# A change to a kernel

A Trainium2 kernel in raw Bass. Each change is traced through the code before it is run; then its result is given, and at the end why.

## The inputs

From the reference program:

~~~python
kernel_name = 'mk_early_fusion_embed_d4_tok_img256_r4_62a28f'
~~~

The reference program's inputs, by name, type and shape:

~~~text
x: float32 [4, 64, 64, 1]
x_txt: int32 [4, 512]
L0_tok_p_w: float32 [32, 3]
L0_tok_p_b: float32 [32]
L0_tok_fw: float32 [4, 2, 32, 32, 12, 12, 2]
L0_tok_w1_w: float32 [4, 32, 32]
L0_tok_w1_b: float32 [4, 32]
L0_tok_w2_w: float32 [4, 32, 32]
L0_tok_w2_b: float32 [4, 32]
L0_tok_q1_w: float32 [4, 32]
L0_tok_q1_b: float32 [4]
L0_tok_q2_w: float32 [1, 4]
L0_tok_q2_b: float32 [1]
L0_txt_turns: float32 [50257, 4]
L0_txt_poly_coeffs: float32 [4, 5, 64]
L0_attn_ln1_g: float32 [64]
L0_attn_ln1_b: float32 [64]
L0_attn_qkv_w: float32 [64, 192]
L0_attn_qkv_b: float32 [192]
L0_attn_bias_table: float32 [1023]
L0_attn_scale: float32 []
L0_attn_proj_w: float32 [64, 64]
L0_attn_proj_b: float32 [64]
L0_attn_ln2_g: float32 [64]
L0_attn_ln2_b: float32 [64]
L0_ffn_hl_w: float32 [4, 16, 64]
L0_ffn_hl_b: float32 [4, 16]
L0_ffn_wq: float32 [4, 4, 16, 16]
L0_ffn_wk: float32 [4, 16, 16]
L0_ffn_wv: float32 [4, 16, 16]
L0_ffn_gate_w: float32 [4, 4, 64]
L0_ffn_gate_b: float32 [4, 4]
L0_ffn_ln_g: float32 [16]
L0_ffn_ln_b: float32 [16]
L0_ffn_fc1_w: float32 [16, 16]
L0_ffn_fc1_b: float32 [16]
L0_ffn_fc2_w: float32 [16, 16]
L0_ffn_fc2_b: float32 [16]
L0_ffn_fnorm_g: float32 [16]
L0_ffn_fnorm_b: float32 [16]
L0_ffn_fgate_w: float32 [4, 64]
L1_attn_qkv_w: float32 [64, 192]
L1_attn_qkv_b: float32 [192]
L1_attn_proj_w: float32 [64, 64]
L1_attn_proj_b: float32 [64]
L1_attn_ln1_g: float32 [64]
L1_attn_ln1_b: float32 [64]
L1_attn_w1: float32 [64, 256]
L1_attn_b1: float32 [256]
L1_attn_w2: float32 [256, 64]
L1_attn_b2: float32 [64]
L1_attn_ln2_g: float32 [64]
L1_attn_ln2_b: float32 [64]
L1_ffn_ln1_w: float32 [64]
L1_ffn_ln2_w: float32 [64]
L1_ffn_wq: float32 [64, 64]
L1_ffn_wk: float32 [32, 64]
L1_ffn_wv: float32 [32, 64]
L1_ffn_wo: float32 [64, 64]
L1_ffn_router_w: float32 [8, 64]
L1_ffn_w1: float32 [8, 170, 64]
L1_ffn_w2: float32 [8, 64, 170]
L1_ffn_w3: float32 [8, 170, 64]
L2_attn_Wq: float32 [64, 64]
L2_attn_Wk: float32 [64, 64]
L2_attn_Wv: float32 [64, 64]
L2_attn_Wo: float32 [64, 64]
L2_ffn_Wg: float32 [64, 8]
L2_ffn_bg: float32 [8]
L2_ffn_W1: float32 [8, 64, 128]
L2_ffn_b1: float32 [8, 128]
L2_ffn_W2: float32 [8, 128, 64]
L2_ffn_b2: float32 [8, 64]
L3_attn_Wq: float32 [64, 64]
L3_attn_bq: float32 [64]
L3_attn_Wk: float32 [64, 64]
L3_attn_bk: float32 [64]
L3_attn_Wv: float32 [64, 64]
L3_attn_bv: float32 [64]
L3_ffn_gamma: float32 [64]
L3_ffn_beta: float32 [64]
L3_ffn_Wr: float32 [64, 8]
L3_ffn_br: float32 [8]
L3_ffn_W1: float32 [8, 64, 128]
L3_ffn_b1: float32 [8, 128]
L3_ffn_W2: float32 [8, 128, 64]
L3_ffn_b2: float32 [8, 64]
~~~

## The kernel

This version passes the check below. Parts that the changes do not touch are left out, as marked.

~~~python
from contextlib import ExitStack
import numpy as np
import concourse.bass as bass
from concourse import mybir
ALU = mybir.AluOpType
ACT = mybir.ActivationFunctionType
AX = mybir.AxisListType
F32 = mybir.dt.float32
BF16 = mybir.dt.bfloat16
I32 = mybir.dt.int32
U32 = mybir.dt.uint32
B, S, Q, T, D = 4, 576, 96, 6, 64
IMG, TXT = 64, 512
C, G, KX, KY, HALF = 32, 64, 24, 12, 288
NEG = -1.0e30
# ... lines 16 to 19 left out
        self.eng, self.sem, self.n = eng, sem, 0
# ... lines 21 to 24 left out
def wide(ap, shape):
    return ap.to_broadcast(shape)
# ... lines 27 to 29 left out
    for _ in range(4):
# ... lines 31 to 56 left out
def halves(ap):
    return ap.rearrange("p (c n) -> p c n", c=2)
class Attention:
    def __init__(self, nc, st, name, ps, maps, dv, causal, q_of, k_of, v_of, out_of, mask=None, strip=None):
        self.ps, self.maps, self.dv, self.causal = ps, maps, dv, causal
        self.q_of, self.k_of, self.v_of, self.out_of, self.mask, self.strip = q_of, k_of, v_of, out_of, mask, strip
        sb = lambda n, shape: st.enter_context(nc.sbuf_tensor(f"{name}_{n}", shape, F32))
        self.probs = sb("probs", [Q, 2, S])
        self.probs_t = sb("probs_t", [Q, 2, T, Q])
        self.neg_max = sb("neg_max", [Q, 4])
# ... lines 67 to 73 left out
        self.units = [(t, m) for t in range(T) for m in range(maps)]
# ... lines 75 to 81 left out
        turned = self.ps[0:Q, 4:6, :].rearrange("p b (k n) -> p (b k) n", n=128)
# ... lines 83 to 123 left out
    def vector(self, dve, link):
        n = len(self.units)
        turned = self.ps[0:Q, 4:6, :].rearrange("p b (k n) -> p (b k) n", n=128)
        for step in range(n + 2):
# ... lines 128 to 150 left out
            if step >= 2 and self.units[step - 2][1] == self.maps - 1:
# ... lines 152 to 156 left out
                prod = self.ps[0:Q, 6 + t % 2, 0:self.maps * self.dv].rearrange("p (m d) -> p m d", m=self.maps)
# ... lines 158 to 164 left out
class SplitAttention:
    def __init__(self, nc, st, name, ps, groups, members, ident, mask, mask_t, v1, out_of):
        self.ps, self.G, self.E, self.M = ps, groups, members, groups * members
        self.ident, self.mask, self.mask_t, self.v1, self.out_of = ident, mask, mask_t, v1, out_of
        sb = lambda n, shape, dt=F32: st.enter_context(nc.sbuf_tensor(f"{name}_{n}", shape, dt))
# ... lines 170 to 173 left out
        self.kT = sb("kT", [99, self.G, S], BF16)
        self.probs_t = sb("probs_t", [Q, 2, self.E, Q])
        self.neg_max = sb("neg_max", [Q, 2, self.M])
# ... lines 177 to 204 left out
    def copy_stacks(self, eng, copy, parity, done):
        for i, load in enumerate(self.loads):
# ... lines 207 to 210 left out
            if load[0] == "k":
                dst, n = self.kT[0:96, :, Q * t:Q * t + Q], self.G
            else:
                m = load[2] * self.per_bank
                dst, n = self.qT[0:96, m:m + self.per_bank, Q * t:Q * t + Q], self.per_bank
            copy(dst, self.bank16(i % 8, slice(0, 96), n)).then_inc(done, 1)
    def tensor_stacks(self, pe):
        for i, load in enumerate(self.loads):
# ... lines 219 to 223 left out
            if load[0] == "k":
                src, n = self.k_stack[:, t, :, :], self.G
            else:
                m = load[2] * self.per_bank
                src, n = self.q_stack[:, t, m:m + self.per_bank, :], self.per_bank
            dst = self.bank16(i % 8, slice(0, 96), n)
# ... lines 230 to 234 left out
    def tensor(self, pe):
        self.tensor_stacks(pe)
        M, E, G = self.M, self.E, self.G
        def scores(t, m):
# ... lines 239 to 244 left out
            dst = self.ps[0:Q, b:b + 2, :].rearrange("p b n -> p (b n)")
# ... lines 246 to 254 left out
        def turn_max(t):
            pe.wait_ge(self.parts_ready, t + 1)
            for r in range(self.rounds):
                dst = self.bank16(2 * r, slice(96, 99), self.per_bank)
# ... lines 259 to 261 left out
        def turned_scores(j):
# ... lines 263 to 267 left out
            dst = self.ps[0:Q, 4 + j % 2, 0:E * Q].rearrange("p (e n) -> p e n", e=E)
# ... lines 269 to 274 left out
        def product(j):
# ... lines 276 to 283 left out
            mm.then_inc(self.product_ready, 1)
# ... lines 285 to 303 left out
    def scalar(self, act):
        self.copy_stacks(act, act.copy, 1, self.stack_copied_s)
        j = 0
        for t in range(T):
# ... lines 308 to 312 left out
            for _ in range(self.G * (t + 1)):
                act.wait_ge(self.turned_ready, j + 1)
                if j >= 2:
                    act.wait_ge(self.product_ready, j - 1)
                act.activation(self.probs_t[:, j % 2, :, :],
                               self.ps[0:Q, 4 + j % 2, 0:self.E * Q].rearrange("p (e n) -> p e n", e=self.E),
                               ACT.Exp).then_inc(self.probs_ready, 1)
                j += 1
    def vector(self, dve, link):
        M = self.M
        self.copy_stacks(dve, dve.tensor_copy, 0, self.stack_copied_v)
        def finish(t):
            dve.wait_ge(self.product_ready, self.G * (t + 1) * (t + 2) // 2)
            prod = self.ps[0:Q, 6 + t % 2, 0:17 * M].rearrange("p (m d) -> p m d", m=M)
# ... lines 327 to 329 left out
            dve.sem_inc(self.out_ready, 1)
        for t in range(T):
            for m in range(M):
# ... lines 333 to 335 left out
                dve.tensor_reduce(self.neg_max[:, t % 2, m:m + 1], s, AX.X, ALU.max, negate=True).then_inc(self.max_ready, 1)
# ... lines 337 to 339 left out
            dve.sem_inc(self.parts_ready, 1)
# ... lines 341 to 343 left out
def build(nc, a, out, upto=99):
    ctx = ExitStack()
    with ctx:
        def sb(name, shape, dt=F32):
            return ctx.enter_context(nc.sbuf_tensor(name, shape, dt))
        ps = ctx.enter_context(nc.psum_tensor("ps", [128, 8, 512], F32))
        h_in = nc.dram_tensor("h_tokens", (B, S, D), F32, kind="Internal").ap()
        h_mid = nc.dram_tensor("h_after_attention", (B, S, D), F32, kind="Internal").ap()
        sx_all = nc.dram_tensor("head_inputs", (B, S, D), F32, kind="Internal").ap()
        ident = sb("ident", [128, 128])
        causal = sb("causal", [Q, Q])
        keep = sb("keep", [Q, Q])
# ... lines 356 to 361 stand in the diff
        ones = sb("ones", [1, Q])
        att_scale = sb("att_scale", [Q, 1])
        strip = sb("strip", [Q, S + S - Q])
        rows = {}
# ... lines 366 to 374 left out
                        ("l1a_qkv", 192), ("l1a_proj", 64), ("l1a_w1", 256), ("l3a_qkv", 192)):
            w[n] = sb("w_" + n, [D + 1, cols])
        for n, shape in (("l0f_qkv", [D, 384]),
                         ("l0f_gate", [128, 2, 8]), ("l0f_fgate", [D, 4]),
# ... lines 379 to 385 stand in the diff
            w[n] = sb("w_" + n, shape)
        h = sb("h", [Q, T, D])
        x = sb("x", [Q, T, D])
        y = sb("y", [Q, T, D])
        sq = sb("sq", [Q, T, D])
        st = sb("st", [Q, 4, 24])
        xT = sb("xT", [D + 1, S])
        yT = sb("yT", [D + 1, S])
        resid = sb("resid", [Q, T, D])
        previous = []
        class Stage:
            def __init__(self, name):
                self.name, self.st, self.sems = name, ExitStack(), []
            def sb(self, name, shape, dt=F32):
                return self.st.enter_context(nc.sbuf_tensor(f"{self.name}_{name}", shape, dt))
            def sem(self, name):
                s = ctx.enter_context(nc.semaphore(f"{self.name}_{name}"))
                self.sems.append(s)
                return s
# ... lines 405 to 422 left out
        def two(b, p):
            return ps[0:p, b:b + 2, 0:HALF]
        def tiles(b, width=D):
            return ps[0:Q, b, 0:T * width].rearrange("p (t n) -> p t n", t=T)
        def turn(pe, b, src, width=D):
            for t in range(T):
                mm = pe.transpose(ps[0:width, b + t // 3, Q * (t % 3):Q * (t % 3) + Q], src[:, t, :], ident[0:Q, 0:Q])
            return mm
        def by_feature(pe, b, weight, src):
            for c in range(2):
                mm = pe.matmul(ps[0:weight.shape[1], b + c, 0:HALF], weight, src[:, HALF * c:HALF * c + HALF],
                               start=True, stop=True)
            return mm
        def by_token(pe, b, src, weight):
            n = weight.shape[1]
            for t in range(T):
                mm = pe.matmul(ps[0:Q, b, n * t:n * t + n], src[:, Q * t:Q * t + Q], weight, start=True, stop=True)
            return mm
# ... lines 441 to 445 left out
        def softmax_last(dve, link, e, st):
            p, g, n = e.shape
            total = st[0:p, 0, 0:g]
# ... lines 449 to 455 left out
        def heads(t):
            return t[:, :, :].rearrange("p t (n d) -> p (t n) d", n=4)
        def layer0_ffn(b):
            with Stage("l0f") as sg:
                loaded, tensor_done, vector_done, scalar_done, vchain = (
                    sg.sem(n) for n in ("h_loaded", "tensor_step", "vector_step", "scalar_step", "vector_chain"))
                qk = sg.sb("qk", [Q, T, 20, 16])
                v1 = sg.sb("v1", [Q, T, 4, 17])
                live = sg.sb("live", [Q, T, D])
                ao = sg.sb("ao", [Q, T, 16, 16])
# ... lines 466 to 478 left out
                def _(dve):
# ... lines 480 to 503 left out
                    turned = ps[:, 0:3, :].rearrange("p b (k n) -> p (b k) n", n=128)[:, :, 0:Q]
# ... lines 505 to 552 left out
                def _(pe):
# ... lines 554 to 566 left out
                    for i in range(12):
                        src = ao[:, i // 2, 8 * (i % 2):8 * (i % 2) + 8, :].rearrange("p m d -> p (m d)")
# ... lines 569 to 587 left out
        def layer1_attention():
            with Stage("l1a") as sg:
                tensor_done, vector_done, scalar_done, vchain = (
                    sg.sem(n) for n in ("tensor_step", "vector_step", "scalar_step", "vector_chain"))
                qk = sg.sb("qk", [Q, T, 2, D])
                v1 = sg.sb("v1", [Q, T, D + 1])
                qT = sg.sb("qT", [D, S])
                kT = sg.sb("kT", [D, S])
# ... lines 596 to 676 left out
                def _(pe):
# ... lines 678 to 711 left out
                    for t in range(T):
                        dst = ps[0:Q, 6, D * t:D * t + D]
# ... lines 714 to 724 left out
        def layer1_ffn():
            with Stage("l1f") as sg:
# ... lines 727 to 737 left out
                kT = sg.sb("kT", [128, S])
                ao = sg.sb("ao", [Q, T, D])
# ... lines 740 to 754 left out
                units = [(e, c, n) for e in range(8) for c in range(2) for n in range(2)]
# ... lines 756 to 759 left out
                def _(dve):
# ... lines 761 to 769 left out
                    flat = ps[0:Q, 2:4, :].rearrange("p b n -> p (b n)")[:, 0:768]
# ... lines 771 to 801 left out
                    dve.sem_inc(vector_done, 1)
# ... lines 803 to 805 left out
                    total = st[:, 0, 0:T]
# ... lines 807 to 816 left out
                    for u, (e, c, n) in enumerate(units):
# ... lines 818 to 820 left out
                        dve.tensor_tensor(hidden[:, e % 2, c, HALF * n:HALF * n + HALF], silu[:, u % 2, :],
                                          ps[0:HP, 2 + u % 2, 0:HALF], ALU.mult).then_inc(hidden_ready, 1)
# ... lines 823 to 827 left out
                def _(act):
                    att.scalar(act)
                    act.wait_ge(vector_done, 9)
                    act.activation(probs[:, :, :], probs[:, :, :], ACT.Exp).then_inc(scalar_done, 1)
                    for u in range(len(units)):
# ... lines 833 to 835 left out
                        act.activation(silu[:, u % 2, :], ps[0:HP, u % 2, 0:HALF], ACT.Silu).then_inc(silu_ready, 1)
                @block.tensor
                def _(pe):
                    pe.wait_ge(vector_done, 1)
                    turn(pe, 0, y).then_inc(tensor_done, 1)
# ... lines 841 to 846 left out
                    turn(pe, 0, qp[:, :, :, :].rearrange("p t n d -> p t (n d)"), 128).then_inc(tensor_done, 1)
                    turn(pe, 4, kp[:, :, :, :].rearrange("p t n d -> p t (n d)"), 128).then_inc(tensor_done, 1)
# ... lines 849 to 851 left out
                    turn(pe, 0, ao).then_inc(tensor_done, 1)
                    pe.wait_ge(vector_done, 6)
                    by_token(pe, 2, yT[0:D, :], w["l1f_wo"][:, :]).then_inc(tensor_done, 1)
                    pe.wait_ge(vector_done, 7)
                    turn(pe, 4, y).then_inc(tensor_done, 1)
                    pe.wait_ge(vector_done, 8)
                    by_token(pe, 6, yT[0:D, :], w["l1f_router"][:, :]).then_inc(tensor_done, 1)
# ... lines 859 to 867 left out
                    for u, (e, c, n) in enumerate(units):
                        if u >= 2:
                            pe.wait_ge(hidden_ready, u - 1)
                        for bank, m in ((u % 2, "l1f_w1"), (2 + u % 2, "l1f_w3")):
                            mm = pe.matmul(ps[0:HP, bank, 0:HALF], w[m][:, e, HP * c:HP * c + HP],
                                           yT[0:D, HALF * n:HALF * n + HALF], start=True, stop=True)
                        mm.then_inc(up_ready, 1)
                        if c == n == 1 and e >= 1:
# ... lines 876 to 922 stand in the diff
                @block.vector
                def _(dve):
                    link = Chain(dve, vchain)
                    layer_norm(dve, link, x[:, :, :], h[:, :, :], sq[:, :, :], st, 1e-5)
# ... lines 927 to 1032 stand in the diff
                    sg.sem(n) for n in ("tensor_step", "vector_step", "scalar_step", "vector_chain"))
                qT = sg.sb("qT", [D, S])
                kT = sg.sb("kT", [D, S])
                v = sg.sb("v", [Q, T, D])
                o = sg.sb("o", [Q, T, D])
                att = Attention(nc, sg.st, "l3a_att", ps, 1, D, False,
                                lambda m, t: qT[:, Q * t:Q * t + Q], lambda m, s, e: kT[:, s:e],
# ... lines 1040 to 1046 left out
                def _(dve):
                    link = Chain(dve, vchain)
                    layer_norm(dve, link, x[:, :, :], h[:, :, :], sq[:, :, :], st, 1e-5)
                    dve.sem_inc(vector_done, 1)
                    dve.wait_ge(tensor_done, 1)
                    dve.tensor_copy(halves(xT[0:D, :]), two(0, D)).then_inc(vector_done, 1)
                    dve.wait_ge(tensor_done, 3)
                    dve.tensor_copy(halves(kT[:, :]), two(4, D)).then_inc(vector_done, 1)
# ... lines 1055 to 1058 left out
                def _(act):
                    act.wait_ge(tensor_done, 2)
                    act.mul(halves(qT[:, :]), two(2, D), 0.125).then_inc(scalar_done, 1)
                    act.wait_ge(tensor_done, 4)
                    act.copy(v[:, :, :], tiles(6)).then_inc(scalar_done, 1)
                    att.scalar(act)
                @block.tensor
                def _(pe):
                    pe.wait_ge(vector_done, 1)
                    turn(pe, 0, x).then_inc(tensor_done, 1)
                    pe.wait_ge(vector_done, 2)
                    by_feature(pe, 2, w["l3a_qkv"][:, 0:64], xT).then_inc(tensor_done, 1)
                    by_feature(pe, 4, w["l3a_qkv"][:, 64:128], xT).then_inc(tensor_done, 1)
                    by_token(pe, 6, xT, w["l3a_qkv"][:, 128:192]).then_inc(tensor_done, 1)
# ... lines 1073 to 1075 left out
        def moe_layer(name, bias_row, router, w1, b1, w2, b2, soft):
            with Stage(name) as sg:
                tensor_done, vector_done, scalar_done, vchain = (
                    sg.sem(n) for n in ("tensor_step", "vector_step", "scalar_step", "vector_chain"))
                up_ready, hidden_ready, down_ready, added = (
                    sg.sem(n) for n in ("up_ready", "hidden_ready", "down_ready", "added"))
# ... lines 1082 to 1096 left out
                def _(dve):
# ... lines 1098 to 1102 left out
                    dve.sem_inc(vector_done, 1)
                    dve.wait_ge(tensor_done, 1)
                    dve.tensor_copy(halves(xT[0:D, :]), two(0, D)).then_inc(vector_done, 1)
# ... lines 1106 to 1137 left out
                def _(act):
# ... lines 1139 to 1141 left out
                    for u in range(16):
# ... lines 1143 to 1146 left out
                        act.activation(hidden[:, e % 2, HALF * n:HALF * n + HALF], ps[:, n, 0:HALF], ACT.Gelu,
                                       bias=b1[:, e:e + 1]).then_inc(hidden_ready, 1)
                @block.tensor
                def _(pe):
# ... lines 1151 to 1154 left out
                    def down(e):
# ... lines 1156 to 1158 left out
                        by_token(pe, 4 + e % 2, hidden[:, e % 2, :], w2[:, e, :]).then_inc(down_ready, 1)
# ... lines 1160 to 1169 left out
                    turn(pe, 2, share, 8).then_inc(tensor_done, 1)
                    pe.wait_ge(vector_done, 5)
                    by_token(pe, 7, shareT, b2[:, :]).then_inc(tensor_done, 1)
        def row1(ap, n, p=Q):
            return wide(ap.rearrange("(a n) -> a n", a=1), [p, n])
        with Stage("load") as sg:
            loaded = sg.sem("loaded")
            zeroed = sg.sem("zeroed")
            tables_loaded = sg.sem("tables_loaded")
# ... lines 1179 to 1181 left out
            def _(dve):
# ... lines 1183 to 1185 left out
                dve.memset(xT[D:D + 1, :], 1.0).then_inc(zeroed, 1)
# ... lines 1187 to 1192 left out
            def _(sp):
                def load(dst, src):
                    sp.dma_start(dst, src).then_inc(loaded, 16)
                    count[0] += 16
                for dst, src in ((ident, "c_ident"), (causal, "c_causal"), (keep, "c_keep")):
                    sp.dma_start(dst[:, :], a[src]).then_inc(tables_loaded, 16)
# ... lines 1199 to 1211 left out
                def with_bias(n, weight, bias):
                    load(w[n][0:D, :], weight)
                    load(w[n][D:D + 1, :], bias.rearrange("(a n) -> a n", a=1))
# ... lines 1215 to 1220 left out
                for j, n in enumerate("qkv"):
# ... lines 1222 to 1225 left out
                load(w["l1f_qkv"][:, 0:64], a["l1_wqT"])
                load(w["l1f_qkv"][:, 64:96], a["l1_wkT"])
                load(w["l1f_qkv"][:, 96:128], a["l1_wvT"])
                load(w["l1f_wo"][:, :], a["l1_woT"])
                load(w["l1f_router"][:, :], a["l1_routerT"])
# ... lines 1231 to 1238 stand in the diff
                    load(w[f"l{l}f_w1"][:, :, :], a[f"L{l}_ffn_W1"].rearrange("e d h -> d e h"))
                    load(w[f"l{l}f_w2"][:, :, :], a[f"L{l}_ffn_W2"].rearrange("e h d -> h e d"))
                    load(w[f"l{l}f_b2"][:, :], a[f"L{l}_ffn_b2"])
                    load(w[f"l{l}f_b1"][:, :], a[f"l{l}_b1T"])
                sp.wait_ge(zeroed, 7)
# ... lines 1244 to 1260 left out
        with nc.Fori(0, B) as b:
            with Stage("l0a") as sg:
                loaded = sg.sem("h_loaded")
                tensor_done = sg.sem("tensor_step")
                vector_done = sg.sem("vector_step")
                scalar_done = sg.sem("scalar_step")
                vchain = sg.sem("vector_chain")
                stored = sg.sem("stored")
                qT = sg.sb("qT", [D, S])
                kT = sg.sb("kT", [D, S])
# ... lines 1271 to 1288 left out
                def _(dve):
# ... lines 1290 to 1297 left out
                    dve.tensor_copy(halves(xT[0:D, :]), two(0, D)).then_inc(vector_done, 1)
                    dve.wait_ge(tensor_done, 3)
                    dve.tensor_copy(halves(kT[:, :]), two(4, D)).then_inc(vector_done, 1)
# ... lines 1301 to 1303 left out
                    dve.tensor_copy(halves(yT[0:D, :]), two(0, D)).then_inc(vector_done, 1)
# ... lines 1305 to 1310 left out
                    dve.sem_inc(vector_done, 2)
                    layer_norm(dve, link, x[:, :, :], h[:, :, :], sq[:, :, :], st, 1e-5)
                    dve.sem_inc(vector_done, 1)
# ... lines 1314 to 1391 left out
def fourier(nc, a, ps, ident, h_in, Stage, clear_previous, end_of_pass):
    NX = G // 2
    with ExitStack() as keepers:
        def sb(name, shape, dt=F32):
            return keepers.enter_context(nc.sbuf_tensor("fno_" + name, shape, dt))
# ... lines 1397 to 1467 left out
        with nc.Fori(0, 4) as layer:
            with Stage("fno") as sg:
# ... lines 1470 to 1589 left out
                def _(dve):
# ... lines 1591 to 1599 left out
                    for g in range(4):
                        for b in range(B):
                            for k in range(2):
                                src = ps[C * b:C * b + C, k, 0:288].rearrange("p (y c k) -> p y c k", y=6, c=2)
                                ins = dve.tensor_copy(modes[C * g:C * g + C, b, 6 * k:6 * k + 6, :, :],
# ... lines 1605 to 1607 left out
                    flat = modes[:, :, :, :, :].rearrange("p b y c k -> p (b y) c k")
# ... lines 1609 to 1611 left out
                    for j3 in range(2):
                        dve.wait_ge(did["mix"], j3 + 1)
                        for g in range(4):
                            k0 = 6 * g + 3 * j3
                            for b in range(B):
                                src = ps[C * g:C * g + C, 2 * g + j3, 0:288].rearrange("p (j y c b) -> p j (y c) b", j=3, y=KY, c=2)
                                dst = mixed[:, b, :, :, k0:k0 + 3].rearrange("p y c j -> p j (y c)")
                                ins = dve.tensor_copy(dst, src[:, :, :, b])
# ... lines 1620 to 1629 left out
                    for k in range(8):
                        dve.wait_ge(did["conv2"], k + 1)
                        part = field[:, 4 * k:4 * k + 4, :]
# ... lines 1633 to 1635 left out
        with Stage("img") as sg:
            turned, copied, read, acted, done, fin = (sg.sem(n) for n in
# ... lines 1638 to 1677 left out
def text(nc, a, ps, ident, h_in, Stage, clear_previous):
    N = 16
    with Stage("txt") as sg:
# ... lines 1681 to 1690 left out
        loaded, gathered, ready, turned, copied, made, stored, vchain, emb_done = (sg.sem(n) for n in (
# ... lines 1692 to 1710 left out
        def _(dve):
            link = Chain(dve, vchain)
            dve.wait_ge(gathered, 16 * N)
            flat = lambda t: t[:, :, :].rearrange("p n t -> p (n t)")
# ... lines 1715 to 1725 left out
            for d in range(2, 5):
                ins = dve.tensor_tensor(pw[:, :, d], pw[:, :, d - 1], flat(whole), ALU.mult)
                link(ins)
            dve.sem_inc(ready, 1)
            for k in range(4):
                dve.wait_ge(turned, k + 1)
# ... lines 1732 to 1736 left out
        def _(pe):
            pe.wait_ge(ready, 1)
            for n in range(N):
                mm = pe.transpose(ps[0:20, n // 4, 128 * (n % 4):128 * (n % 4) + 128],
                                  powers[:, n, :, :].rearrange("p t d -> p (t d)"), ident[:, :])
                if n % 4 == 3:
                    mm.then_inc(turned, 1)
# ... lines 1744 to 1747 left out
                               start=True, stop=True)
                if n % 8 == 7:
                    mm.then_inc(made, 1)
def tables():
    f = np.float32
# ... lines 1753 to 1758 stand in the diff
    fr = np.outer(np.arange(S, dtype=f), inv)
    t["c_cos"] = np.ascontiguousarray(np.cos(fr).astype(f).reshape(T, Q, 8).transpose(1, 0, 2))
    t["c_sin"] = np.ascontiguousarray(np.sin(fr).astype(f).reshape(T, Q, 8).transpose(1, 0, 2))
    xs = np.arange(G)
    ky = np.arange(KY)
    kx = np.concatenate([np.arange(12), np.arange(G - 12, G)])
    ty = 2 * np.pi * ((xs[:, None] * ky[None, :]) % G) / G
    tx = 2 * np.pi * ((xs[:, None] * kx[None, :]) % G) / G
    yf = np.zeros((2, G, 2, KY, 2))
    for p in range(2):
        yf[p, :, p, :, 0], yf[p, :, p, :, 1] = np.cos(ty), -np.sin(ty)
    t["c_y_fwd"] = yf.reshape(128, 48).astype(f)
    xf = np.zeros((2, G, 2, KX))
    xf[0, :, 0], xf[0, :, 1], xf[1, :, 0], xf[1, :, 1] = np.cos(tx), -np.sin(tx), np.sin(tx), np.cos(tx)
    t["c_x_fwd"] = (xf.reshape(128, 48) / G).astype(f)
    xi = np.zeros((2, KX, 2, G))
# ... lines 1775 to 1784 left out
def layouts(v):
    o = dict(v)
    c = np.ascontiguousarray
    idx = np.clip(np.arange(Q)[:, None] * 0 + (np.arange(S + S - Q)[None, :] - np.arange(Q)[:, None]) - (S - Q) + S - 1,
                  0, v["L0_attn_bias_table"].shape[0] - 1)
    o["bias_strip"] = c(v["L0_attn_bias_table"][idx])
    o["hl_wT"] = c(v["L0_ffn_hl_w"].reshape(64, 64).T)
# ... lines 1792 to 1795 left out
    o["l0_fc1T"] = c(v["L0_ffn_fc1_w"].T)
    o["l0_fc2T"] = c(v["L0_ffn_fc2_w"].T)
    o["l0_fgateT"] = c(v["L0_ffn_fgate_w"].T)
    for n, s in (("l1_wqT", "wq"), ("l1_wkT", "wk"), ("l1_wvT", "wv"), ("l1_woT", "wo"), ("l1_routerT", "router_w")):
        o[n] = c(v["L1_ffn_" + s].T)
# ... lines 1801 to 1808 stand in the diff
    o["w1_T"] = c(v["L0_tok_w1_w"].transpose(0, 2, 1))
    o["w2_T"] = c(v["L0_tok_w2_w"].transpose(0, 2, 1))
    o["q1_T"] = c(v["L0_tok_q1_w"].T)
    o["q2_T"] = c(v["L0_tok_q2_w"].T)
    used = ("bias_table", "hl_w", "ffn_wq", "ffn_wk", "ffn_wv", "ffn_wo", "gate_w", "fc1_w", "fc2_w", "router_w",
# ... lines 1814 to 1816 left out
def prepare(nc, inputs, upto=99):
    arrays = {}
    args = {}
    for name, x in {**layouts({k: np.asarray(x) for k, x in inputs.items()}), **tables()}.items():
        if x.ndim == 0:
            x = x.reshape(1)
        arrays["in_" + name] = np.ascontiguousarray(x)
# ... lines 1824 to 1834 left out
~~~

## The check

Each version is built for the chip and then run in the instruction-level simulator with its race detector on. The run must end, and the outputs must be finite and agree with the reference within bounds. A version can fail by a data race, a semaphore race, a deadlock, NaN or inf, wrong values, a read of memory that it has not written, or a refusal by the build. The simulator fills memory that was never written with NaN and refuses most reads of bytes that still belong to an earlier tile.

## Change 1, to the kernel above

~~~diff
--- before.py
+++ after.py
@@ -356,6 +356,7 @@
         ident16 = sb("ident16", [Q, Q], BF16)
         mask16 = sb("mask16", [Q, Q], BF16)
         mask16_t = sb("mask16_t", [Q, Q], BF16)
+        causal32 = sb("causal32", [128, 32])
         iota8 = sb("iota8", [Q, 8])
         cos_t = sb("cos_t", [Q, T, 8])
         sin_t = sb("sin_t", [Q, T, 8])
@@ -379,7 +380,7 @@
                          ("l1a_w2", [128, 2, 64]), ("l1a_b2", [1, 64]),
                          ("l1f_qkv", [D, 128]), ("l1f_wo", [D, 64]), ("l1f_router", [D, 8]),
                          ("l1f_w1", [D, 8, HID]), ("l1f_w3", [D, 8, HID]), ("l1f_w2", [HP, 8, 2, D]),
-                         ("l2a_q", [D, 64]), ("l2a_k", [D, 64]), ("l2a_v", [D, 64]), ("l2a_o", [D, 64]),
+                         ("l2a_q", [D, 64]), ("l2a_k", [D, 64]), ("l2a_v", [16, 4, D]), ("l2a_o", [16, 4, D]),
                          ("l2f_g", [D, 8]), ("l2f_w1", [D, 8, 128]), ("l2f_w2", [128, 8, D]), ("l2f_b2", [8, D]),
                          ("l3f_r", [D, 8]), ("l3f_w1", [D, 8, 128]), ("l3f_w2", [128, 8, D]), ("l3f_b2", [8, D]),
                          ("l2f_b1", [128, 8]), ("l3f_b1", [128, 8])):
@@ -876,47 +877,34 @@
                             down(e - 1)
                     down(7)
         def layer2_attention():
+            H, R = 4, D // 2
+            NT = S // R
+            KC = (S + 127) // 128
+            COLS = 6 * R
             with Stage("l2a") as sg:
                 tensor_done, vector_done, scalar_done, vchain = (
                     sg.sem(n) for n in ("tensor_step", "vector_step", "scalar_step", "vector_chain"))
-                spread, spread_copied, best_ready, exp_ready, weights_ready, turned, turned_copied, product_ready = (
-                    sg.sem(n) for n in ("spread", "spread_copied", "best_ready", "exp_ready", "weights_ready", "turned",
-                                        "turned_copied", "product_ready"))
-                q = sg.sb("q", [Q, T, D])
+                pick_ready, spread, spread_copied, paired, best_ready, exp_ready, total_ready, diagonal_ready, turned, \
+                    turned_copied, product_ready = (sg.sem(n) for n in (
+                        "pick_ready", "spread", "spread_copied", "paired_passes", "best_ready", "exp_ready", "total_ready",
+                        "diagonal_ready", "turned", "turned_copied", "product_ready"))
+                q = sg.sb("q", [128, NT, 16])
                 kT = sg.sb("kT", [D, S])
-                v = sg.sb("v", [Q, T, D])
-                keys = sg.sb("keys", [Q, 2, 16, S])
-                score = sg.sb("score", [Q, 2, S])
-                taken = sg.sb("taken", [Q, 2, S])
-                weight = sg.sb("weight", [Q, 2, S])
-                weightT = sg.sb("weightT", [Q, 2, T, Q])
-                best = sg.sb("best", [Q, 2, 8])
-                neg_max = sg.sb("neg_max", [Q, 2])
-                total = sg.sb("total", [Q, T, 4])
-                ao = sg.sb("ao", [Q, T, D])
+                wvo = sg.sb("wvo", [D, H, D])
+                vo = sg.sb("vo", [128, KC, H, D])
+                pick = sg.sb("pick", [D, 16, H, R])
+                keys = sg.sb("keys", [128, 16, S])
+                score = sg.sb("score", [128, 4, S])
+                taken = sg.sb("taken", [128, 2, S])
+                weight = sg.sb("weight", [128, 4, S])
+                diagonal = sg.sb("diagonal", [128, 2, 128])
+                weightT = sg.sb("weightT", [128, 2, KC, 128])
+                best = sg.sb("best", [128, 4, 8])
+                neg_max = sg.sb("neg_max", [128, 4])
+                total = sg.sb("total", [128, 4])
                 block = sg.block()
-                units = [(n, t) for n in range(4) for t in range(T)]
-                turned_ps = ps[0:Q, 4:6, :].rearrange("p b (k n) -> p (b k) n", n=128)
-                def copy_turned(act, i):
-                    act.wait_ge(turned, i + 1)
-                    if i >= 2:
-                        act.wait_ge(product_ready, i - 1)
-                    k = units[i][1] + 1
-                    act.copy(weightT[:, i % 2, 0:k, :], turned_ps[:, 0:k, 0:Q]).then_inc(turned_copied, 1)
-                def turn_weights(pe, i):
-                    n, t = units[i]
-                    pe.wait_ge(weights_ready, i + 1)
-                    if i >= 1:
-                        pe.wait_ge(turned_copied, i)
-                    for k in range(t + 1):
-                        mm = pe.transpose(turned_ps[:, k, 0:Q], weight[:, i % 2, Q * k:Q * k + Q], ident[0:Q, 0:Q])
-                    mm.then_inc(turned, 1)
-                    pe.wait_ge(turned_copied, i + 1)
-                    col = D * t + 16 * n
-                    for k in range(t + 1):
-                        mm = pe.matmul(ps[0:Q, 7, col:col + 16], weightT[:, i % 2, k, :], v[:, k, 16 * n:16 * n + 16],
-                                       start=(k == 0), stop=(k == t))
-                    mm.then_inc(product_ready, 1)
+                pairs = [(t, t + 1) for t in range(0, NT, 2)]
+                rows_of = lambda k, t: min(128, R * (t + 1) - 128 * k)
                 @block.sync
                 def _(sp):
                     clear_previous(sp, sg.sems)
@@ -927,106 +915,185 @@
                     dve.sem_inc(vector_done, 1)
                     dve.wait_ge(tensor_done, 1)
                     dve.tensor_copy(halves(xT[0:D, :]), two(0, D)).then_inc(vector_done, 1)
-                    dve.wait_ge(tensor_done, 2)
-                    dve.tensor_copy(q[:, :, :], tiles(6)).then_inc(vector_done, 1)
+                    dve.wait_ge(tensor_done, 4)
+                    dve.tensor_copy(q[:, :, :].rearrange("p t d -> p (t d)"), ps[:, 6, 0:16 * NT]).then_inc(vector_done, 1)
                     dve.wait_ge(vector_done, 3)
-                    def weigh(i):
-                        n, t = units[i]
-                        dve.wait_ge(exp_ready, i + 1)
-                        e = weight[:, i % 2, 0:Q * (t + 1)]
-                        dve.scalar_tensor_tensor(e, taken[:, i % 2, 0:Q * (t + 1)], 2 * NEG, e, ALU.is_le, ALU.mult,
-                                                 accum_out=total[:, t, n:n + 1]).then_inc(weights_ready, 1)
-                    for i, (n, t) in enumerate(units):
-                        L = Q * (t + 1)
-                        s = score[:, i % 2, 0:L]
-                        if i >= 2:
-                            dve.wait_ge(exp_ready, i - 1)
-                        if t == 0:
-                            dve.wait_ge(spread_copied, 16 * n + 16)
-                        link(dve.tensor_scalar(s, keys[:, n % 2, 0, 0:L], q[:, t, 16 * n:16 * n + 1], None, ALU.add))
+                    issued = [0]
+                    def alternate(ins):
+                        ins.then_inc(paired, 1)
+                        issued[0] += 1
+                        if issued[0] >= 2:
+                            dve.wait_ge(paired, issued[0] - 1)
+                    def weigh(t):
+                        dve.wait_ge(exp_ready, t + 1)
+                        e = weight[:, t % 4, 0:R * (t + 1)]
+                        link(dve.scalar_tensor_tensor(e, taken[:, t % 2, 0:R * (t + 1)], 2 * NEG, e, ALU.is_le, ALU.mult,
+                                                      accum_out=total[:, t % 4:t % 4 + 1]))
+                        dve.reciprocal(total[:, t % 4:t % 4 + 1], total[:, t % 4:t % 4 + 1]).then_inc(total_ready, 1)
+                    for p, pair in enumerate(pairs):
+                        part = lambda buf, t: buf[:, t % 4, 0:R * (t + 1)]
+                        dve.wait_ge(spread_copied, 8 * -(-R * (pair[1] + 1) // COLS))
+                        if p >= 2:
+                            dve.wait_ge(exp_ready, pair[1] - 3)
+                        for t in pair:
+                            alternate(dve.tensor_scalar(part(score, t), keys[:, 0, 0:R * (t + 1)], q[:, t, 0:1], None, ALU.add))
                         for d in range(1, 16):
-                            link(dve.scalar_tensor_tensor(s, keys[:, n % 2, d, 0:L], q[:, t, 16 * n + d:16 * n + d + 1], s,
-                                                          ALU.add, ALU.max))
-                        link(dve.tensor_tensor(s[:, Q * t:L], s[:, Q * t:L], causal[:, :], ALU.add))
-                        link(dve.max(best[:, i % 2, :], s))
-                        link(dve.tensor_scalar(neg_max[:, i % 2:i % 2 + 1], best[:, i % 2, 0:1], -1.0, None, ALU.mult))
-                        if i >= 2:
-                            dve.wait_ge(weights_ready, i - 1)
-                        dve.match_replace(taken[:, i % 2, 0:L], best[:, i % 2, :], s, 3 * NEG).then_inc(best_ready, 1)
-                        if i >= 1:
-                            weigh(i - 1)
-                    weigh(len(units) - 1)
-                    dve.wait_ge(weights_ready, len(units))
-                    dve.wait_ge(product_ready, len(units))
-                    flat = total[:, :, :].rearrange("p t n -> p (t n)")
-                    link(dve.reciprocal(flat, flat))
-                    prod = ps[0:Q, 7, 0:384].rearrange("p (g d) -> p g d", d=16)
-                    dve.tensor_tensor(heads(ao), prod, wide(flat.unsqueeze(2), [Q, 24, 16]), ALU.mult).then_inc(vector_done, 1)
-                    dve.wait_ge(tensor_done, 5)
-                    dve.tensor_copy(halves(xT[0:D, :]), two(0, D)).then_inc(vector_done, 1)
-                    dve.wait_ge(tensor_done, 6)
-                    link(dve.tensor_tensor(h[:, :, :], h[:, :, :], tiles(2), ALU.add))
+                            for t in pair:
+                                alternate(dve.scalar_tensor_tensor(part(score, t), keys[:, d, 0:R * (t + 1)], q[:, t, d:d + 1],
+                                                                   part(score, t), ALU.add, ALU.max))
+                        for t in pair:
+                            diag = score[:, t % 4, R * t:R * t + R]
+                            alternate(dve.tensor_tensor(diag, diag, causal32[:, :], ALU.add))
+                        for t in pair:
+                            alternate(dve.max(best[:, t % 4, :], part(score, t)))
+                        for t in pair:
+                            alternate(dve.tensor_scalar(neg_max[:, t % 4:t % 4 + 1], best[:, t % 4, 0:1], -1.0, None, ALU.mult))
+                        dve.wait_ge(paired, issued[0])
+                        dve.sem_inc(best_ready, 2)
+                        if p >= 1:
+                            for t in pairs[p - 1]:
+                                weigh(t)
+                            dve.wait_ge(total_ready, pair[0])
+                        for t in pair:
+                            alternate(dve.match_replace(taken[:, t % 2, 0:R * (t + 1)], best[:, t % 4, :], part(score, t), 3 * NEG))
+                    dve.wait_ge(paired, issued[0])
+                    for t in pairs[-1]:
+                        weigh(t)
+                    dve.wait_ge(product_ready, NT)
+                    link(dve.tensor_tensor(h[:, :, :], h[:, :, :], tiles(7), ALU.add))
                 @block.scalar
                 def _(act):
+                    act.copy(pick[:, :, :, :], wide(ident[0:D, 0:D].rearrange("p (n d) -> p d n", n=H).unsqueeze(3),
+                                                    [D, 16, H, R])).then_inc(pick_ready, 1)
+                    act.wait_ge(tensor_done, 2)
+                    act.copy(wvo[:, :, :].rearrange("p n o -> p (n o)"), ps[0:D, 4, 0:H * D]).then_inc(scalar_done, 1)
                     act.wait_ge(tensor_done, 3)
-                    act.copy(halves(kT[:, :]), two(4, D)).then_inc(scalar_done, 1)
-                    act.wait_ge(tensor_done, 4)
-                    act.copy(v[:, :, :], tiles(3)).then_inc(scalar_done, 1)
-                    def spread_out(r):
-                        n = r // 16
-                        if r % 16 == 0 and n >= 2:
-                            act.wait_ge(best_ready, T * (n - 1))
-                        act.wait_ge(spread, r + 1)
-                        act.copy(halves(keys[:, n % 2, r % 16, :]), two(2 * (r % 2), Q)).then_inc(spread_copied, 1)
-                    for r in range(16):
-                        spread_out(r)
-                    r = 16
-                    for i, (n, t) in enumerate(units):
-                        for _ in range(3 if n < 3 else 0):
-                            if r < 16 * (n + 2):
-                                spread_out(r)
-                                r += 1
-                        L = Q * (t + 1)
-                        act.wait_ge(best_ready, i + 1)
-                        if i >= 2:
-                            act.wait_ge(turned, i - 1)
-                        act.activation(weight[:, i % 2, 0:L], score[:, i % 2, 0:L], ACT.Exp,
-                                       bias=neg_max[:, i % 2:i % 2 + 1]).then_inc(exp_ready, 1)
-                        if i >= 1:
-                            copy_turned(act, i - 1)
-                    copy_turned(act, len(units) - 1)
+                    act.copy(halves(kT[:, :]), two(2, D)).then_inc(scalar_done, 1)
+                    act.wait_ge(tensor_done, 5)
+                    flat = vo[:, :, :, :].rearrange("p k n o -> p (k n o)")
+                    act.copy(flat[:, 0:1024], ps[:, 4:6, :].rearrange("p b n -> p (b n)")).then_inc(scalar_done, 1)
+                    act.copy(flat[0:S - 512, 1024:1280], ps[0:S - 512, 7, 0:256]).then_inc(scalar_done, 1)
+                    def spread_out(s):
+                        act.wait_ge(spread, s + 1)
+                        c, d = s // 8, 2 * (s % 8)
+                        act.copy(keys[:, d:d + 2, COLS * c:COLS * c + COLS],
+                                 ps[:, s % 2, 0:2 * COLS].rearrange("p (d n) -> p d n", d=2)).then_inc(spread_copied, 1)
+                    def diagonal_out(t):
+                        act.wait_ge(total_ready, t + 1)
+                        if t >= 2:
+                            act.wait_ge(turned, t - 1)
+                        act.activation(diagonal[:, t % 2, :], ident[:, :], ACT.Copy,
+                                       scale=total[:, t % 4:t % 4 + 1]).then_inc(diagonal_ready, 1)
+                    def turned_out(t):
+                        act.wait_ge(turned, t + 1)
+                        if t >= 2:
+                            act.wait_ge(product_ready, t - 1)
+                        full, b = R * (t + 1) // 128, 2 + 2 * (t % 2)
+                        src = ps[:, b:b + 2, :].rearrange("p b (k n) -> p (b k) n", n=128)
+                        if full:
+                            act.copy(weightT[:, t % 2, 0:full, :], src[:, 0:full, :]).then_inc(turned_copied, 1)
+                        else:
+                            act.sem_inc(turned_copied, 1)
+                        if R * (t + 1) % 128:
+                            r = rows_of(full, t)
+                            act.copy(weightT[0:r, t % 2, full, :], src[0:r, full, :]).then_inc(turned_copied, 1)
+                        else:
+                            act.sem_inc(turned_copied, 1)
+                    for s in range(8):
+                        spread_out(s)
+                    s = 8
+                    for p, pair in enumerate(pairs):
+                        for _ in range(3 if s < 24 else 0):
+                            if s < 24:
+                                spread_out(s)
+                                s += 1
+                        for t in pair:
+                            act.wait_ge(best_ready, t - t % 2 + 2)
+                            if t >= 4:
+                                act.wait_ge(turned, t - 3)
+                            act.activation(weight[:, t % 4, 0:R * (t + 1)], score[:, t % 4, 0:R * (t + 1)], ACT.Exp,
+                                           bias=neg_max[:, t % 4:t % 4 + 1]).then_inc(exp_ready, 1)
+                        if p >= 1:
+                            for t in pairs[p - 1]:
+                                diagonal_out(t)
+                                turned_out(t)
+                    for t in pairs[-1]:
+                        diagonal_out(t)
+                        turned_out(t)
                 @block.tensor
                 def _(pe):
+                    for n in range(H):
+                        mm = pe.matmul(ps[0:D, 4, D * n:D * n + D], w["l2a_v"][:, n, :], w["l2a_o"][:, n, :], start=True, stop=True)
                     pe.wait_ge(vector_done, 1)
                     turn(pe, 0, x).then_inc(tensor_done, 1)
+                    pe.sem_inc(tensor_done, 1)
                     pe.wait_ge(vector_done, 2)
                     xf = xT[0:D, :]
-                    by_token(pe, 6, xf, w["l2a_q"][:, :]).then_inc(tensor_done, 1)
-                    by_feature(pe, 4, w["l2a_k"][:, :], xf).then_inc(tensor_done, 1)
-                    by_token(pe, 3, xf, w["l2a_v"][:, :]).then_inc(tensor_done, 1)
+                    by_feature(pe, 2, w["l2a_k"][:, :], xf).then_inc(tensor_done, 1)
+                    for t in range(NT):
+                        for n in range(H):
+                            mm = pe.matmul(ps[R * n:R * n + R, 6, 16 * t:16 * t + 16], xf[:, R * t:R * t + R],
+                                           w["l2a_q"][:, 16 * n:16 * n + 16], start=True, stop=True)
+                    mm.then_inc(tensor_done, 1)
+                    pe.wait_ge(scalar_done, 1)
+                    for k in range(KC):
+                        n = min(128, S - 128 * k)
+                        dst = ps[0:n, 4 + k // 2, 256 * (k % 2):256 * (k % 2) + 256] if k < 4 else ps[0:n, 7, 0:256]
+                        mm = pe.matmul(dst, xf[:, 128 * k:128 * k + n], wvo[:, :, :], start=True, stop=True)
+                    mm.then_inc(tensor_done, 1)
                     pe.wait_ge(scalar_done, 2)
-                    def spread_in(r):
-                        if r >= 2:
-                            pe.wait_ge(spread_copied, r - 1)
-                        for c in range(2):
-                            mm = pe.matmul(ps[0:Q, 2 * (r % 2) + c, 0:HALF], wide(ident[0:D, r:r + 1], [D, Q]),
-                                           kT[:, HALF * c:HALF * c + HALF], start=True, stop=True)
+                    pe.wait_ge(pick_ready, 1)
+                    def spread_in(s):
+                        if s >= 2:
+                            pe.wait_ge(spread_copied, s - 1)
+                        c = s // 8
+                        for j in range(2):
+                            d = 2 * (s % 8) + j
+                            mm = pe.matmul(ps[:, s % 2, COLS * j:COLS * j + COLS],
+                                           pick[:, d, :, :].rearrange("p n i -> p (n i)"),
+                                           kT[:, COLS * c:COLS * c + COLS], start=True, stop=True)
                         mm.then_inc(spread, 1)
-                    for r in range(16):
-                        spread_in(r)
-                    r = 16
-                    for i, (n, t) in enumerate(units):
-                        for _ in range(3 if n < 3 else 0):
-                            if r < 16 * (n + 2):
-                                spread_in(r)
-                                r += 1
-                        if i >= 1:
-                            turn_weights(pe, i - 1)
-                    turn_weights(pe, len(units) - 1)
-                    pe.wait_ge(vector_done, 4)
-                    turn(pe, 0, ao).then_inc(tensor_done, 1)
-                    pe.wait_ge(vector_done, 5)
-                    by_token(pe, 2, xf, w["l2a_o"][:, :]).then_inc(tensor_done, 1)
+                    def turn_weights(t):
+                        pe.wait_ge(diagonal_ready, t + 1)
+                        if t == 0:
+                            pe.wait_ge(scalar_done, 4)
+                        if t >= 2:
+                            pe.wait_ge(turned_copied, 2 * t - 2)
+                        b = 2 + 2 * (t % 2)
+                        dst = ps[:, b:b + 2, :].rearrange("p b (k n) -> p (b k) n", n=128)
+                        chunks = range(-(-R * (t + 1) // 128))
+                        for k in chunks:
+                            r = rows_of(k, t)
+                            mm = pe.matmul(dst[0:r, k, :], weight[:, t % 4, 128 * k:128 * k + r], diagonal[:, t % 2, :],
+                                           start=True, stop=True)
+                        mm.then_inc(turned, 1)
+                    def products(t):
+                        pe.wait_ge(turned_copied, 2 * t + 2)
+                        chunks = range(-(-R * (t + 1) // 128))
+                        out = ps[R * (t % 3):R * (t % 3) + R, 7, D * (t // 3):D * (t // 3) + D]
+                        for k in chunks:
+                            for n in range(H):
+                                r = rows_of(k, t)
+                                mm = pe.matmul(out, weightT[0:r, t % 2, k, R * n:R * n + R], vo[0:r, k, n, :],
+                                               start=(k == n == 0), stop=(k == chunks[-1] and n == H - 1))
+                        mm.then_inc(product_ready, 1)
+                    for s in range(8):
+                        spread_in(s)
+                    s = 8
+                    for p, pair in enumerate(pairs):
+                        for _ in range(3):
+                            if s < 24:
+                                spread_in(s)
+                                s += 1
+                        if p >= 1:
+                            for t in pairs[p - 1]:
+                                turn_weights(t)
+                            for t in pairs[p - 1]:
+                                products(t)
+                    for t in pairs[-1]:
+                        turn_weights(t)
+                    for t in pairs[-1]:
+                        products(t)
         def layer3_attention():
             with Stage("l3a") as sg:
                 tensor_done, vector_done, scalar_done, vchain = (
@@ -1231,8 +1298,11 @@
                 load(w["l1f_w1"][:, :, :], a["l1_w1T"])
                 load(w["l1f_w3"][:, :, :], a["l1_w3T"])
                 load(w["l1f_w2"][:, :, :, :], a["l1_w2T"].rearrange("e (c p) n -> p e c n", p=HP))
-                for n in "qkvo":
+                for n in "qk":
                     load(w["l2a_" + n][:, :], a["l2_w%sT" % n])
+                for n in "vo":
+                    load(w["l2a_" + n][:, :, :], a["l2_w%s_heads" % n])
+                load(causal32[:, :], a["c_causal32"])
                 load(w["l2f_g"][:, :], a["L2_ffn_Wg"])
                 load(w["l3f_r"][:, :], a["L3_ffn_Wr"])
                 for l in "23":
@@ -1753,6 +1823,7 @@
     t = {"c_ident": np.eye(128, dtype=f)}
     r = np.arange(Q)
     t["c_causal"] = np.where(r[None, :] > r[:, None], f(NEG), f(0)).astype(f)
+    t["c_causal32"] = np.tile(t["c_causal"][0:32, 0:32], (4, 1))
     t["c_keep"] = (r[None, :] >= r[:, None]).astype(f)
     t["c_iota8"] = np.tile(np.arange(8, dtype=f), (Q, 1))
     inv = 1.0 / 10000.0 ** (np.arange(0, 16, 2, dtype=f) / 16)
@@ -1801,8 +1872,10 @@
     o["l1_w1T"] = c(v["L1_ffn_w1"].transpose(2, 0, 1))
     o["l1_w3T"] = c(v["L1_ffn_w3"].transpose(2, 0, 1))
     o["l1_w2T"] = c(v["L1_ffn_w2"].transpose(0, 2, 1))
-    for n in "qkvo":
+    for n in "qk":
         o["l2_w%sT" % n] = c(v["L2_attn_W" + n].T)
+    o["l2_wv_heads"] = c(v["L2_attn_Wv"].reshape(4, 16, D).transpose(1, 0, 2))
+    o["l2_wo_heads"] = c(v["L2_attn_Wo"].T.reshape(4, 16, D).transpose(1, 0, 2))
     o["l2_b1T"] = c(v["L2_ffn_b1"].T)
     o["l3_b1T"] = c(v["L3_ffn_b1"].T)
     o["p_wT"] = c(v["L0_tok_p_w"].T)
~~~

### Trace

1. The hunks in the diff's order.
   - New persistent SBUF tensor `causal32` [128,32].
   - `l2a_v` and `l2a_o` become [16,4,64].
   - `layer2_attention` is rewritten with four heads on 128 partitions (32n+i) and 18 row tiles of 32 tokens. It touches banks 0-7, the semaphores `tensor_done`, `vector_done`, `scalar_done`, `vchain`, eleven named ones, and new stage buffers.
   - The loads gain per-head weights and `c_causal32`.
   - `tables()` and `layouts()` gain the matching arrays.

2. Constants: R=32, NT=18, KC=5, COLS=192, nine pairs (0,1)...(16,17). Space: old `keys` was 2·16·576·4 = 73,728 B and is now 36,864 B. The new `pick` takes 8,192 B, `vo` and `weightT` 5,120 B each, `score` and `weight` 9,216 B each. The stage shrinks. Persistent growth is 128+2·768 = 1,664 B; the total for other stages cannot be formed.

3. Host arrays. `Wv.reshape(4,16,D).transpose(1,0,2)` is [dim, head, in]; `Wo.T` reshaped is [dim, head, out]. `matmul(ps[0:D,4,...], w["l2a_v"][:,n,:], w["l2a_o"][:,n,:])` gives [in, out] per head, as `wvo` needs. `np.tile(...,(4,1))` is [128,32]. The names match the loads. Closed.

4. Are q and the keys aligned by head? q matmuls write `ps[R*n:R*n+R, 6, 16*t:16*t+16]`, starts 0/32/64/96, M=32, all legal column positions; columns end at 288. `pick[k,d,n,i]` equals ident[k,16n+d], so a spread puts kT row 16n+d on partitions 32n..32n+31. Each spread fills 2·192 = 384 columns of bank `s%2`, within 512. Closed.

5. Spread timing. Is `keys` complete before use? DVE waits 8·ceil(32(t1+1)/192): 8 for pairs 0-2, 16 for pairs 3-5, 24 for pairs 6-8. ACT has 8 before the loop, 11 at p=0, 14 at p=1, 17 at p=2, and 24 by p=5. Pair 3 gets 16 from p=2 and pair 6 gets 24 from p=5, each before ACT waits on that pair's scores. Later writes go to other columns than those being read. Bank `s%2` is guarded by `spread_copied >= s-1`. No deadlock here.

6. DVE chains. `alternate` waits for issued-1, so the instruction two back has completed before the next is issued. In pair order a,b,a,b each in-place `score` update depends exactly two back. Before `sem_inc(best_ready, 2)` stands `wait_ge(paired, issued[0])`, so both `neg_max` values have landed. `match_replace` follows that full wait and the previous pair's `weigh` calls, which link on their reads of `taken`. Closed.

7. Slot reuse. Pair (4,5) waits `exp_ready >= 2` before overwriting score slots 0,1; the last pair (16,17) waits 14. ACT's exp for t=4 waits `turned >= 1`, and for t=17 `turned >= 14`, so weight slot `t%4` is free. `total[:,t%4]` is rewritten only after exp t, which followed the turn t-4 and thus its diagonal. `diagonal` waits `turned >= t-1`; `weightT` waits `product_ready >= t-1`. All cover the same slot's earlier reader.

8. Transposition and products. The matmul of `weight[:, 128k:128k+r]` with `diagonal` yields the transposed weights scaled by the reciprocal. For t=17 k=4, r=64; `vo[0:64,4]` is written by the copy from bank 7. For t=2, full=0, r=96; for t=3, full=1 and no remainder. Every row read was copied. Output goes to `ps[32*(t%3)..., 7, 64*(t//3)...]`, which is token 32t+i as `tiles(7)` reads it. Each start clears bits only over finished groups: the Trainium skill's PSUM page says the first-matmul flag clears bits, not data.

9. Banks. Bank 4 (`wvo`) is read before `scalar_done` 1 allows `vo` into it. K in 2,3 is read by `scalar_done` 2; `vo` in 4,5,7 by 4, and `turn_weights(0)` waits for 4. Turn t uses banks 2,3 or 4,5 and waits `turned_copied >= 2t-2`, the copies through t-2. Closed.

10. Can the pairwise pipeline lock? At p=1 ACT issues exp 2,3, then `diagonal_out(0)`, `turned_out(0)`, `diagonal_out(1)`, `turned_out(1)`. PE does turns 0,1 then products 0,1; turn 1 needs diagonal 1, which of the turns and products needs only turn 0. At p=8, `turned_out(15)` needs 14 products, issued one pair earlier. After the loop the same order covers 16,17. No cycle.

11. The `act.sem_inc(turned_copied, 1)` beside a copy: can the wait see the count early? `products(t)` needs 2t+2, so both the copy's increment and the bare one. For t=0 a third increment would come from `turned_out(1)`, which waits for turn 1, behind diagonal 1, queued on ACT behind copy 0; ACT is FIFO. The odd intermediate count is never waited for. Closed.

12. `tensor_done`. PE issues
   `turn(pe, 0, x).then_inc(tensor_done, 1)`
   `pe.sem_inc(tensor_done, 1)`
   with no wait between them. DVE issues
   `dve.wait_ge(tensor_done, 1)`
   `dve.tensor_copy(halves(xT[0:D, :]), two(0, D))`.
   Which increment meets value 1? The turn is six transposes into banks 0 and 1, and its increment fires on completion of the last. The second is a standalone semaphore operation. The PSUM page states that the sequencer waits only for earlier instructions to be dispatched, not completed, and that an increment on a trailing sequencer instruction is not a completion signal. So the count can become 1 by `sem_inc` while transposes are still in flight, and DVE would read banks 0 and 1 while PE writes them.

13. Does a later line order this? PE's next wait is `vector_done >= 2`, which stands after `sem_inc` and is itself fed by that DVE copy. ACT's `wait_ge(tensor_done, 2)` needs both increments and, with matmuls in program order, is sound for `wvo`. Nothing separates the two for the DVE wait of 1. By contrast, step 6's `sem_inc` has a wait on its producers before it.

14. Remaining: `ACT.Copy` with a per-partition `scale`. The skill gives ACTIVATE a pointer scale; any builder restriction on Copy is not shown. All DVE operands start at partition 0, so no quadrant mismatch.

15. Weighing: data layout, slots, banks and pipeline close. The open fault is step 12: a wait for 1 that two unordered increments can meet, early in the stage. It would be reported as a semaphore race ahead of the bank 0 overlap that follows from it. The doubt is whether the simulator lets a standalone increment overtake the transposes. The forecast is a semaphore race.

Verdict before the run: it fails with a semaphore race (chance of passing: 42 in 100).

### Result

The version failed with a semaphore race.

~~~text
SemaphoreRace: DVE (I-6158) waits for semaphore $203 l2a_tensor_step >= 1, which can be met by PE (I-7241) (incremented it to 1) and also by PE (I-7242) (incremented it to 2): on hardware the wait may pass after either.
~~~

## Trying a fix

Step 12 found it: DVE I-6158 is the wait for 1 before the xT copy, PE I-7241 the increment on the turn, and I-7242 the bare `pe.sem_inc(tensor_done, 1)`. That increment has to follow PE's `vector_done >= 2`, which the DVE copy feeds; later counts then stay unchanged.

~~~diff
--- before.py
+++ after.py
@@ -1027,6 +1027,6 @@
                     pe.wait_ge(vector_done, 1)
                     turn(pe, 0, x).then_inc(tensor_done, 1)
+                    pe.wait_ge(vector_done, 2)
                     pe.sem_inc(tensor_done, 1)
-                    pe.wait_ge(vector_done, 2)
                     xf = xT[0:D, :]
                     by_feature(pe, 2, w["l2a_k"][:, :], xf).then_inc(tensor_done, 1)
~~~

The second increment now comes after the DVE wait for 1 and its copy, so only the completed turn can meet that wait. ACT's wait for 2 still follows the `wvo` matmuls, and counts 3, 4 and 5 are unchanged. DVE does not depend on ACT before the copy, so no cycle arises. No space is added. The remaining risk is a second fault in the new pipeline, such as the bare `turned_copied` increments, whose waits count both halves. Chance of passing: 80 in 100.

The patched version passed the check.

The pass confirms that moving the bare increment behind PE's `vector_done >= 2` removes the race; the patched version was not run on a chip. It cures the fault: the DVE copy now comes before count 2. It gives up letting ACT copy `wvo` beside the xT copy. "has to follow" is too strong: an increment attached to the last `wvo` matmul, with DVE waiting for 2, would also do by the code, untested.

## Why change 1 failed

The rule that decides the case is on the Trainium skill's PSUM page: the sequencer waits only for the dispatch of earlier engine instructions, so a standalone increment behind them, with no wait on them and no drain between, signals no completion. Before the change, the turn's own increment was followed directly by PE's `vector_done` wait, which the DVE copy feeds.

On a chip (not run) an early pass would let DVE read stale transposes or collide with PE in a bank, which the PSUM page describes as an error with wrong data.

The trace in hindsight. The forecast was right, and steps 12 and 13 decided it. Recounted numbers hold: 18 tiles, nine pairs, `keys` 73,728 to 36,864 B, growth 1,664 B, spread waits 8, 16 and 24. Step 11's bare increments stand in the patched version too, with only the full count 2t+2 or 2t-2 awaited. Step 14's doubt about `ACT.Copy` with a per-partition `scale` is settled for build and simulator, since the patched version keeps that line. Step 15's doubt whether the checker lets a bare increment stand for the transposes is settled by the message.

To carry over. When a bare `sem_inc` is put right behind an engine-attached increment of the same semaphore to shift later counts, check every wait for the lower count: either increment may meet it, and the bare one proves no completion. The bare increment is safe once it is ordered after that wait, or after the increment that the wait counts.
